# A change to a kernel

A Trainium2 kernel in raw Bass. Each change is traced through the code before it is run; then its result is given, and at the end why.

## The inputs

From the reference program:

~~~python
kernel_name = 'mk_gps_d1_gnn_r8_8e0326'
~~~

The reference program's inputs, by name, type and shape:

~~~text
x: float32 [384, 1024]
src: int32 [6528]
dst: int32 [6528]
edge_type_5: int32 [6528]
L0_gnn_edge_type_weights: float32 [4]
L0_gnn_wq: float32 [1024, 1024]
L0_gnn_bq: float32 [1024]
L0_gnn_wk: float32 [1024, 1024]
L0_gnn_bk: float32 [1024]
L0_gnn_wv: float32 [1024, 1024]
L0_gnn_bv: float32 [1024]
L0_gnn_wiq: float32 [1024, 1024]
L0_gnn_biq: float32 [1024]
L0_gnn_wik: float32 [1024, 1024]
L0_gnn_bik: float32 [1024]
L0_gnn_wiv: float32 [1024, 1024]
L0_gnn_biv: float32 [1024]
L0_gnn_wo: float32 [1024, 1024]
L0_gnn_bo: float32 [1024]
L0_mix_Wqkv: float32 [1024, 3072]
L0_mix_W1: float32 [64, 64]
L0_mix_b1: float32 [64]
L0_mix_W2: float32 [64, 1]
L0_mix_b2: float32 [1]
L0_mix_Wout: float32 [1024, 1024]
L0_mix_bout: float32 [1024]
L0_ffn_q_node_w: float32 [15, 1024]
L0_ffn_q_node_b: float32 [15]
L0_ffn_q_w1: float32 [16, 1024, 64]
L0_ffn_q_b1: float32 [16, 64]
L0_ffn_q_w2: float32 [16, 64, 1024]
L0_ffn_q_b2: float32 [16, 1024]
L0_ffn_k_node_w: float32 [15, 1024]
L0_ffn_k_node_b: float32 [15]
L0_ffn_k_w1: float32 [16, 1024, 64]
L0_ffn_k_b1: float32 [16, 64]
L0_ffn_k_w2: float32 [16, 64, 1024]
L0_ffn_k_b2: float32 [16, 1024]
L0_ffn_v_node_w: float32 [15, 1024]
L0_ffn_v_node_b: float32 [15]
L0_ffn_v_w1: float32 [16, 1024, 64]
L0_ffn_v_b1: float32 [16, 64]
L0_ffn_v_w2: float32 [16, 64, 1024]
L0_ffn_v_b2: float32 [16, 1024]
~~~

## The kernel

This version passes the check below. Parts that the changes do not touch are left out, as marked.

~~~python
from contextlib import ExitStack
import concourse.bass as bass
from concourse import mybir
F32 = mybir.dt.float32
F32R = mybir.dt.float32r
BF16 = mybir.dt.bfloat16
I32 = mybir.dt.int32
ALU = mybir.AluOpType
ACT = mybir.ActivationFunctionType
AX_X = mybir.AxisListType.X
P = 128
N = 384
D = 1024
NT = N // P
KT = D // P
MB = 256
GROUPS = D // MB
DH = 64
HG = MB // DH
# ... lines 20 to 26 left out
C_BQKV, C_BIQ, C_BIK, C_BIV, C_B1, C_MB1, C_MB2, C_ETW, C_NB = 0, 24, 32, 40, 48, 72, 73, 74, 78
C_ZERO = C_NB + 48
PP = C_ZERO + 2
U_GNN = 6 * GROUPS
U_OUT = U_GNN + 3 * GROUPS
# ... lines 32 to 44 left out
class Index:
    def __init__(self, base, it=None, step=0):
        self.base, self.it, self.step = base, it, step
    def __add__(self, k):
        return Index(self.base + k, self.it, self.step)
    def value(self, times=1, plus=0):
        fixed = self.base * times + plus
        return fixed if self.it is None else self.it * (self.step * times) + fixed
    def slot(self, k):
        assert self.step % k == 0
        return self.base % k
    def turn(self, k):
        assert self.step % k == 0
        return Index(self.base // k, self.it, self.step // k)
# ... lines 59 to 62 left out
        self.base, self.it, self.per = self.n, it, per
# ... lines 64 to 70 left out
def fill_of(n):
    late = n.base >= U_FFN
    return Index(2 * n.base + PRE + (LN_FILLS - 2 * GROUPS if late else 0), n.it, 2 * n.step)
# ... lines 74 to 77 left out
def t_gnn(g, h, t):
    return Index(T_GNN0 + 12 * g.base + 3 * h + t, g.it, 12 * g.step)
# ... lines 80 to 86 left out
def pv_gnn(g, h):
    return Index(PV_GNN0 + 4 * g.base + h, g.it, 4 * g.step)
PV_NODE = PV_GNN0 + 4 * GROUPS
PV_SEL = PV_NODE + 2
def s_of(kind, g, h, t):
    return Index((0 if kind == "mix" else 12 * GROUPS) + 12 * g.base + 3 * h + t, g.it, 12 * g.step)
# ... lines 93 to 99 left out
def program(nc, x, wstream, ecols, pp_in, table, w1m, w2m, bo, bout, nodes, b2, out):
    with ExitStack() as ctx:
# ... lines 102 to 118 left out
        T_X, T_Q, T_K, T_V = 0, KT, 2 * KT, 3 * KT
# ... lines 120 to 187 left out
        g_full = sem("g_full")
        g_hi = sem("g_hi")
        g_free = sem("g_free")
        s_full = sem("s_full")
        e_in = sem("e_in")
        e_done = sem("e_done")
# ... lines 194 to 196 left out
        o_full = sem("o_full")
# ... lines 198 to 235 left out
        def _(pool):
# ... lines 237 to 282 left out
            def split_lo(n):
                pool.wait_ge(w_hi_ready, n + 1)
                nc.gpsimd.tensor_tensor(flat(w_lo[n % 2][:, :, :]), raw[:, n % 2, :], flat(w_hi[n % 2][:, :, :]),
                                        ALU.subtract).then_inc(w_lo_pool, 1)
            def split_mix(c):
                both = slice(2 * c, 2 * c + 2)
                own.done(nc.gpsimd.tensor_copy(oTm_hi[:, both, :], o_acc[:, both, :]))
                nc.gpsimd.tensor_tensor(oTm_lo[:, both, :], o_acc[:, both, :], oTm_hi[:, both, :],
                                        ALU.subtract).then_inc(split_done, 1)
            def split_gnn(gi):
                pool.wait_ge(o_free, pv_gnn(Index(gi), HG - 1).value(1, 2))
# ... lines 294 to 305 left out
            split_lo(U_GNN + 4)
            split_mix(2)
            split_mix(3)
            for n in (U_GNN + 5, U_GNN + 7, U_GNN + 8, U_GNN + 10, U_GNN + 11):
                split_lo(n)
# ... lines 311 to 317 left out
            split_lo(U_OUT + 1)
            split_gnn(1)
            split_gnn(2)
            pool.wait_ge(g_full, fill_of(Index(U_OUT)).value())
            pool.dma_start(node_raw[:, :, :], nodes).then_inc(node_in, 16)
            pool.dma_start(b2_raw01[:, :, :], b2[:, 0:2, :]).then_inc(b2_in, 16)
            pool.wait_ge(o_free, pv_gnn(Index(GROUPS - 1), HG - 1).value(1, 2))
            pool.dma_start(b2_raw2[:, :], b2[:, 2, :]).then_inc(b2_in, 16)
            split_gnn(3)
            pool.wait_ge(e_done, 3 + S_FFN0)
            own.done(nc.gpsimd.memset(neg_leaf[:, :], -BIG))
            own.done(nc.gpsimd.affine_select(out=neg_leaf[:, :], in_=neg_leaf[:, :], compare_op=ALU.is_ge, fill=0.0,
                                             base=0, pattern=[[1, D]], channel_multiplier=-DH))
            nc.gpsimd.affine_select(out=neg_leaf[:, :], in_=neg_leaf[:, :], compare_op=ALU.is_ge, fill=0.0,
                                    base=DH - 1, pattern=[[-1, D]], channel_multiplier=DH).then_inc(leaf_ready, 1)
            nc.gpsimd.memset(nsel[:, :], 0.0).then_inc(leaf_ready, 1)
        @block.scalar
        def _(act):
# ... lines 336 to 338 left out
            def split_hi(n):
                s = n.slot(2)
                act.wait_ge(raw_in[s], n.turn(2).value(16, 16))
                if n.it is None and U_OUT + 6 <= n.base <= U_FFN:
                    act.wait_ge(wo_full, WO_END[n.base - U_OUT - 6])
                elif not (n.it is None and n.base < 2):
                    act.wait_ge(g_full, fill_of(n + -1).value())
                nc.scalar.activation(flat(w_hi[s][:, :, :]), raw[:, s, :], ACT.Copy).then_inc(w_hi_ready, 1)
            def take_T(n, hi, tile, bias, func=ACT.Identity, tiles=(0, 1)):
                for m in tiles:
# ... lines 349 to 358 left out
            def take_K(n, m, col):
                act.wait_ge(g_full, (fill_of(n) + m).value(1, 1))
                for a, r in enumerate((low, high)):
                    if col is None:
                        ins = nc.scalar.activation(k_st[r, m, a, :], g_bank[m][r, 0:N], ACT.Copy)
                    else:
                        ins = nc.scalar.activation(k_st[r, m, a, :], g_bank[m][r, 0:N], ACT.Identity,
                                                   bias=pp[r, col + m:col + m + 1])
                ins.then_inc(g_hi, 1)
            def take_Q(n, m, col):
                act.wait_ge(g_full, (fill_of(n) + m).value(1, 1))
                for to_own in (True, False):
                    for a, r in enumerate((low, high)):
                        to = r if to_own else (high, low)[a]
                        if col is None:
                            ins = nc.scalar.activation(q_st[to, m, a, :], g_bank[m][r, 0:N], ACT.Copy)
                        else:
                            ins = nc.scalar.activation(q_st[to, m, a, :], g_bank[m][r, 0:N], ACT.Identity,
                                                       bias=pp[r, col + m:col + m + 1])
                ins.then_inc(g_hi, 1)
            def take_V(n, half):
                act.wait_ge(g_full, (fill_of(n) + half).value(1, 1))
                t0, nt = (0, 2) if half == 0 else (2, 1)
                nc.scalar.activation(v_hi[:, t0:t0 + nt],
                                     g_bank[half][:, 0:nt * MB].rearrange("p (t h d) -> p t h d", h=HG, d=DH),
# ... lines 384 to 390 left out
            def take_norm(fill0, t):
                for j in range(2):
                    act.wait_ge(g_full, fill0 + 2 * t + j + 1)
                    nc.scalar.activation(act_hi[:, 4 * j:4 * j + 4, t * P:(t + 1) * P],
# ... lines 395 to 402 left out
            def exps(kind, g, h, tiles=range(NT)):
                for t in tiles:
                    q = s_of(kind, g, h, t)
                    s = q.slot(PR)
                    act.wait_ge(e_in, q.value(1, 1))
                    tile = p_ring[:, s, :]
                    if kind == "gnn":
                        ins = nc.scalar.activation(tile, tile, ACT.Exp, bias=nbias[:, s:s + 1], scale=-1.0,
                                                   accum_out=esum[:, s:s + 1])
                    else:
                        c = HG * t + h
                        ins = nc.scalar.activation(tile, s_bank[q.slot(3)][:, 0:N], ACT.Exp, bias=nbias[:, s:s + 1],
                                                   scale=alpha[:, c:c + 1], accum_out=esum[:, s:s + 1])
                    ins.then_inc(e_done, 1)
            def take_pT(tile_of, tiles=range(NT)):
                for t in tiles:
                    f = tile_of(t)
                    act.wait_ge(t_full, f.value(1, 1))
                    nc.scalar.activation(pT_hi[:, :, t * P:(t + 1) * P],
                                         t_bank[f.slot(2)][:, 0:N].rearrange("p (m n) -> p m n", n=P),
                                         ACT.Copy).then_inc(t_hi, 1)
            def take_o(g, h, o):
                act.wait_ge(o_full, o.value(1, 1))
                to, far = ((low, high), (high, low))[h % 2]
                nc.scalar.activation(o_acc[to, 2 * g.base + h // 2, :], o_bank[far, 0:N], ACT.Copy).then_inc(o_half, 1)
# ... lines 428 to 432 left out
            def tanh_row(g):
                act.wait_ge(t_full, t_mix(g, 0).value(1, 1))
                nc.scalar.activation(row_e[:, :], t_bank[0][0:HG, 0:N], ACT.Tanh, bias=halfb2[0:HG, :],
                                     scale=0.5).then_inc(t_hi, 1)
            def exp_row(g):
                act.wait_ge(row_v, g.value(2, 1))
                nc.scalar.activation(row_e[:, :], row_e[:, :], ACT.Exp, bias=rowneg[0:HG, :], scale=0.5,
                                     accum_out=rowsum[0:HG, :]).then_inc(row_a_sem, 1)
            def take_alpha(g):
                act.wait_ge(t_full, t_mix(g, 1).value(1, 1))
                nc.scalar.activation(alpha, t_bank[1][:, 0:NT * HG], ACT.Copy).then_inc(t_hi, 1)
                act.wait_ge(t_hi, t_mix(g, 1).value(1, 1))
            def take_chain(u, m):
                take_T(Index(chain_unit(u)), act_hi, Index(T_Q + 2 * u), Index(C_BQKV + 2 * u), tiles=(m,))
            split_hi(Index(U_K0))
# ... lines 448 to 455 left out
            split_hi(Index(U_A0))
# ... lines 457 to 460 left out
            for m in range(2):
                take_K(Index(U_K0), m, None)
            act.wait_ge(half_ready, 1)
            hidden(Index(0), 0)
            split_hi(Index(U_Q0))
# ... lines 466 to 470 left out
            split_hi(Index(mix_v(0)))
            take_Q(Index(U_Q0), 0, None)
            take_alpha(Index(0))
            take_Q(Index(U_Q0), 1, None)
            def head_step(g, h, n, take):
                def tile(t):
                    return t_mix(g, 2 + 3 * h + t)
                take_pT(tile, (0, 1))
                if h < HG - 1:
                    exps("mix", g, h + 1, (0,))
                take_pT(tile, (2,))
                split_hi(n + 1)
                if h < HG - 1:
                    exps("mix", g, h + 1, (1, 2))
                take(0)
                take_o(g, h, pv_mix(g, h))
            for gi in range(GROUPS):
                g = Index(gi)
                n = Index(mix_v(gi))
                more = gi < GROUPS - 1
                u = 1 + 3 * gi
                split_hi(n + 1)
                if gi:
                    exps("mix", g, 0)
                    take_V(n, 0)
                else:
                    take_V(n, 0)
                    exps("mix", g, 0)
                take_V(n, 1)
                for h in range(HG):
                    def take(m):
                        if more and h == 2:
                            take_K(n + 3, m, None)
                        elif more:
# ... lines 505 to 507 left out
                        elif h == 2:
                            take_K(n + 3, m, C_BIK)
                        else:
                            take_Q(n + 4, m, C_BIQ)
                    if (gi, h) == (2, 1):
                        act.wait_ge(table_set, 16)
                    head_step(g, h, n + (1 + h), take)
                    if more and h == HG - 1:
                        hidden(g + 1, 0)
                    take(1)
                if more:
                    hidden(g + 1, 1)
                    split_hi(n + 6)
                    tanh_row(g + 1)
                    take_Q(n + 5, 0, None)
# ... lines 523 to 558 stand in the diff
            nc.scalar.activation(flat(node_hi[:, :, :]), flat(node_raw[:, :, :]), ACT.Copy).then_inc(node_hi_ready, 1)
            split_hi(Index(U_OUT + 5))
            split_hi(Index(U_OUT + 6))
            split_hi(Index(U_OUT + 7))
            late = fill_of(Index(U_FFN)).value() - LN_FILLS
            norm(x1, 1, 0)
            norm(x1, 1, 1)
            take_norm(late, 0)
            split_hi(Index(U_FFN))
# ... lines 568 to 572 left out
            def first_linear(f, n, tile):
                split_hi(n + 1)
# ... lines 575 to 579 left out
            for f in range(3):
# ... lines 581 to 585 left out
                if f < 2:
                    with act.Fori(0, 2) as it:
                        for s in range(2):
                            n = Index(U_FFN + 8 * f + 4 + s, it, 2)
                            second_bias(f, n, bass.ds(Index(MB * s, it, 2 * MB).value(), MB))
                            split_hi(n + 1)
                            take_T(n, qf_hi if f == 0 else kf_hi, Index(2 * s, it, 4), None)
            for u in range(GROUPS):
# ... lines 594 to 596 left out
                if u < GROUPS - 1:
                    split_hi(n + 1)
                for half in range(2):
                    take_N(n, half, vf_hi, cols)
            for t in range(NT):
                q = S_FFN0 + t
                act.wait_ge(e_in, q + 1)
                nc.scalar.activation(pf_ring[:, t, :], s_bank[q % 3][:, 0:N], ACT.Exp, bias=nbias[:, t:t + 1],
                                     scale=FFN_SCALE, accum_out=esum[:, t:t + 1]).then_inc(e_done, 1)
# ... lines 606 to 611 left out
        def _(dve):
            own = Steps(dve, dve_step)
            V = nc.vector
            for c, (s, k) in enumerate(((g_free, 2), (e_done, 3), (t_free, 2), (o_free, 1))):
                V.memset(small[:, 153 + c:154 + c], 0.0).then_inc(s, k)
            def split_lo(n):
                s = n.slot(2)
                dve.wait_ge(w_hi_ready, n.value(1, 1))
                V.tensor_tensor(flat(w_lo[s][:, :, :]), raw[:, s, :], flat(w_hi[s][:, :, :]), ALU.subtract) \
                 .then_inc(w_lo_ready, 1)
            low, high = slice(0, DH), slice(DH, P)
            def g_hi_wait(f):
                late = f.base >= fill_of(Index(U_OUT)).value()
                dve.wait_ge(g_hi, (f + (-2 * GROUPS if late else 0)).value(1, 1))
            def take_T(n, hi, lo, tile, bias, tiles=(0, 1)):
                for m in tiles:
# ... lines 628 to 643 left out
            def take_V(n, half):
                g_hi_wait(fill_of(n) + half)
                t0, nt = (0, 2) if half == 0 else (2, 1)
                V.tensor_tensor(v_lo[:, t0:t0 + nt],
                                g_bank[half][:, 0:nt * MB].rearrange("p (t h d) -> p t h d", h=HG, d=DH),
                                v_hi[:, t0:t0 + nt], ALU.subtract).then_inc(g_free, 1)
            def take_K(n, m, col):
                g_hi_wait(fill_of(n) + m)
                for a, (r, other) in enumerate(((low, high), (high, low))):
                    if col is None:
                        ins = V.tensor_tensor(k_st[other, m, a, :], g_bank[m][r, 0:N], k_st[r, m, a, :], ALU.subtract)
                    else:
                        ins = V.scalar_tensor_tensor(k_st[other, m, a, :], g_bank[m][r, 0:N],
                                                     pp[r, col + m:col + m + 1], k_st[r, m, a, :],
                                                     ALU.add, ALU.subtract)
                ins.then_inc(g_free, 1)
            def take_Q(n, m, col):
                g_hi_wait(fill_of(n) + m)
                for a, r in enumerate((low, high)):
                    if col is None:
                        ins = V.tensor_tensor(q_lo[r, m, a, :], g_bank[m][r, 0:N], q_st[r, m, a, :], ALU.subtract)
                    else:
                        ins = V.scalar_tensor_tensor(q_lo[r, m, a, :], g_bank[m][r, 0:N], pp[r, col + m:col + m + 1],
                                                     q_st[r, m, a, :], ALU.add, ALU.subtract)
                ins.then_inc(g_free, 1)
            def join(g, h, o):
                dve.wait_ge(o_half, o_turn(o))
                r = (low, high)[h % 2]
                k = 2 * g.base + h // 2
                V.tensor_tensor(o_acc[r, k, :], o_bank[r, 0:N], o_acc[r, k, :], ALU.add).then_inc(o_free, 1)
# ... lines 674 to 687 left out
            def take_norm(fill0, t):
                for j in range(2):
                    g_hi_wait(Index(fill0 + 2 * t + j))
                    at = act_lo[:, 4 * j:4 * j + 4, t * P:(t + 1) * P]
                    V.tensor_tensor(at, g_bank[j][:, :].rearrange("p (k n) -> p k n", n=P),
                                    act_hi[:, 4 * j:4 * j + 4, t * P:(t + 1) * P], ALU.subtract).then_inc(g_free, 1)
            def normalise(ring, q, slot):
                dve.wait_ge(e_done, q.value(1, 4))
# ... lines 696 to 698 left out
            def maxima(kind, g, h, tiles=range(NT)):
                for t in tiles:
                    q = s_of(kind, g, h, t)
                    s = q.slot(PR)
                    dve.wait_ge(s_full, q.value(1, 1))
                    src = s_bank[q.slot(3)][:, 0:N]
                    if kind == "gnn":
                        V.memset(esum[:, s:s + 1], 0.0)
                        V.tensor_tensor_reduce(out=p_ring[:, s, :], in0=src, in1=mask8[:, t, :], scale=-ATT_SCALE,
                                               scalar=TTR_START, op0=ALU.add, op1=ALU.min,
                                               accum_out=nbias[:, s:s + 1]).then_inc(e_in, 1)
                    else:
                        c = HG * t + h
                        own.done(V.reduce_max(nbias[:, s:s + 1], src, AX_X))
                        V.tensor_tensor(nbias[:, s:s + 1], nbias[:, s:s + 1], nalpha[:, c:c + 1], ALU.mult) \
                         .then_inc(e_in, 1)
            def normals(kind, g, h, tiles=range(NT)):
                for t in tiles:
                    q = s_of(kind, g, h, t)
                    normalise(p_ring, q, q.slot(PR))
            def take_pT(tile_of, tiles=range(NT)):
                for t in tiles:
                    f = tile_of(t)
                    dve.wait_ge(t_hi, f.value(1, 1))
                    cols = slice(t * P, (t + 1) * P)
                    V.tensor_tensor(pT_lo[:, :, cols], t_bank[f.slot(2)][:, 0:N].rearrange("p (m n) -> p m n", n=P),
                                    pT_hi[:, :, cols], ALU.subtract).then_inc(t_free, 1)
# ... lines 726 to 735 left out
            def row_max(g):
                dve.wait_ge(t_hi, t_mix(g, 0).value(1, 1))
                V.reduce_max(rowneg[0:HG, :], row_e[:, :], AX_X).then_inc(t_free, 1)
                dve.wait_ge(t_free, t_mix(g, 0).value(1, 3))
                V.tensor_scalar(rowneg[0:HG, :], rowneg[0:HG, :], -0.5, None, ALU.mult).then_inc(row_v, 1)
            def row_third(g):
                dve.wait_ge(row_a_sem, g.value(1, 1))
                own.done(V.reciprocal(rowinv[0:HG, :], rowsum[0:HG, :]))
                V.tensor_scalar(row_e[:, :], row_e[:, :], rowinv[0:HG, :], ATT_SCALE, ALU.mult, ALU.mult) \
                 .then_inc(row_v, 1)
            def take_alpha(g):
                dve.wait_ge(t_hi, t_mix(g, 1).value(1, 1))
                V.tensor_scalar(nalpha, t_bank[1][:, 0:NT * HG], -1.0, None, ALU.mult).then_inc(t_free, 1)
                dve.wait_ge(t_free, t_mix(g, 1).value(1, 3))
            def take_chain(u, m):
                take_T(Index(chain_unit(u)), act_hi, act_lo, Index(T_Q + 2 * u), Index(C_BQKV + 2 * u), tiles=(m,))
            def add_bias(t):
                own.done(V.tensor_tensor(y_acc[:, t, :], y_acc[:, t, :], bo_b[:, :], ALU.add))
            def add_out(n, half):
                cols = slice((n.base - U_OUT) * MB, (n.base - U_OUT + 1) * MB)
                dve.wait_ge(g_full, (fill_of(n) + half).value(1, 1))
                t0, nt = (0, 2) if half == 0 else (2, 1)
                at = y_acc[:, t0:t0 + nt, cols]
                V.tensor_tensor(at, at, g_bank[half][:, 0:nt * MB].rearrange("p (t m) -> p t m", m=MB),
                                ALU.add).then_inc(g_free, 1)
# ... lines 761 to 765 left out
            split_lo(Index(U_K0))
# ... lines 767 to 769 left out
            V.tensor_scalar(halfb2[0:HG, :], pp[0:HG, C_MB2:C_MB2 + 1], 0.5, None, ALU.mult).then_inc(half_ready, 1)
# ... lines 771 to 776 left out
            split_lo(Index(U_A0))
# ... lines 778 to 788 left out
            take_K(Index(U_K0), 0, None)
            key_tile(3)
            take_K(Index(U_K0), 1, None)
            split_lo(Index(U_Q0))
# ... lines 793 to 798 left out
            split_lo(Index(mix_v(0)))
# ... lines 800 to 802 left out
            take_Q(Index(U_Q0), 0, None)
            take_alpha(Index(0))
            key_tile(9)
            take_Q(Index(U_Q0), 1, None)
            for c in range(10, KEY_TILES):
                key_tile(c)
            for gi in range(GROUPS):
                g = Index(gi)
                n = Index(mix_v(gi))
                more = gi < GROUPS - 1
                u = 1 + 3 * gi
                if gi == 0:
                    split_lo(n + 1)
                    take_V(n, 0)
                    maxima("mix", g, 0)
                    take_V(n, 1)
                    normals("mix", g, 0)
                else:
                    maxima("mix", g, 0)
                    split_lo(n + 1)
                    normals("mix", g, 0)
                    take_V(n, 0)
                    take_V(n, 1)
                for h in range(HG):
                    def take(m):
                        if more and h == 2:
                            take_K(n + 3, m, None)
                        elif more:
# ... lines 831 to 833 left out
                        elif h == 2:
                            take_K(n + 3, m, C_BIK)
                        else:
                            take_Q(n + 4, m, C_BIQ)
                    def tile(t):
                        return t_mix(g, 2 + 3 * h + t)
                    if (gi, h) == (3, 0):
                        dve.wait_ge(edge_out, 16 * ET)
                    take_pT(tile, (0, 1))
                    if h < HG - 1:
                        maxima("mix", g, h + 1, (0, 1))
                    take_pT(tile, (2,))
                    if h < HG - 1:
                        maxima("mix", g, h + 1, (2,))
                        normals("mix", g, h + 1, (0,))
                    split_lo(n + (2 + h))
                    take(0)
                    if h < HG - 1:
                        normals("mix", g, h + 1, (1, 2))
                    join(g, h, pv_mix(g, h))
                    take(1)
                if more:
                    row_max(g + 1)
                    split_lo(n + 6)
                    take_Q(n + 5, 0, None)
                    row_third(g + 1)
# ... lines 860 to 908 stand in the diff
                own.done(V.tensor_tensor(x1[:, t, cols], y_acc[:, t, cols], wo_bank[c][t][:, :], ALU.add))
            split_lo(Index(U_OUT + 3))
            own.done(V.tensor_tensor(bo_b[:, :], bo_b[:, :], bout_b[:, :], ALU.add))
            add_out(Index(U_OUT + 2), 0)
            split_lo(Index(U_OUT + 4))
            add_out(Index(U_OUT + 2), 1)
            add_out(Index(U_OUT + 3), 0)
            split_lo(Index(U_OUT + 5))
            add_out(Index(U_OUT + 3), 1)
            dve.wait_ge(g_free, fill_of(Index(U_OUT + 4)).value(1, 2))
# ... lines 919 to 923 left out
            split_lo(Index(U_OUT + 6))
# ... lines 925 to 929 left out
            split_lo(Index(U_OUT + 7))
# ... lines 931 to 940 left out
            split_lo(Index(U_FFN))
# ... lines 942 to 961 left out
            def first_linear(f, n, tile):
                split_lo(n + 1)
# ... lines 964 to 977 left out
            for f in range(3):
# ... lines 979 to 986 left out
                if f < 2:
                    with dve.Fori(0, 2) as it:
                        for s in range(2):
# ... lines 990 to 992 left out
                            split_lo(n + 1)
                            out_hi, out_lo = ((qf_hi, qf_lo), (kf_hi, kf_lo))[f]
                            take_T(n, out_hi, out_lo, Index(2 * s, it, 4), None)
            for u in range(GROUPS):
# ... lines 997 to 999 left out
                if u < GROUPS - 1:
                    split_lo(n + 1)
                for half in range(2):
                    take_N(n, half, vf_hi, vf_lo, cols)
            for t in range(NT):
                q = S_FFN0 + t
                dve.wait_ge(s_full, q + 1)
                own.done(V.reduce_max(nbias[:, t:t + 1], s_bank[q % 3][:, 0:N], AX_X))
                V.tensor_scalar(nbias[:, t:t + 1], nbias[:, t:t + 1], -FFN_SCALE, None, ALU.mult).then_inc(e_in, 1)
# ... lines 1009 to 1021 left out
        def _(pe):
# ... lines 1023 to 1028 left out
            def unit_ready(n):
                if n.it is None and n.base in ON_POOL:
                    pe.wait_ge(w_lo_pool, lo_turn(n.base) + 1)
                else:
                    pe.wait_ge(w_lo_ready, n.value(1, lo_turn(n.base) + 1 - n.base))
            def taken(f):
                pe.wait_ge(g_free, f.value(1, 2))
            def gemm_T(n, src_hi, src_lo, k0=0, tiles=(0, 1), after=None, halfway=None, at_start=None,
                       at_end=None, between=None):
                s = n.slot(2)
                for m in tiles:
# ... lines 1040 to 1044 left out
                    for k in range(KT):
# ... lines 1046 to 1056 left out
                        if halfway and k == (KT // 2 - 1 if not at_start else KT - 1):
                            halfway()
                        if between:
                            between(m, k)
# ... lines 1061 to 1063 left out
            def gemm_N(n, src_hi, src_lo, k0, half, after=None, halfway=None, at_end=None, between=None):
# ... lines 1065 to 1068 left out
                for t in ((0, 1), (2,))[half]:
                    out = g_bank[half][:, (t % 2) * MB:(t % 2) * MB + MB]
                    c = slice(t * P, (t + 1) * P)
                    for k in range(KT):
# ... lines 1073 to 1079 left out
                        if halfway and (k, t) == ((KT - 1, 0), (KT // 2 - 1, 2))[half]:
                            halfway()
                        if between:
                            between(t, k)
# ... lines 1084 to 1087 left out
                pe.wait_ge(ln_a, NT * n + t + 1)
                for j in range(2):
                    pe.wait_ge(g_free, fill0 + 2 * t + j + 1)
                    for k in range(4 * j, 4 * j + 4):
                        last = nc.tensor.transpose(g_bank[j][:, k % 4 * P:(k % 4 + 1) * P], nat[:, t, k * P:(k + 1) * P],
                                                   ident[:, :])
                    last.then_inc(g_full, 1)
            def head_scores(kind, g, h):
# ... lines 1096 to 1102 stand in the diff
                    mm(out, q_lo[:, m, a, c], k_st[:, m, a, :], start=False, stop=True).then_inc(s_full, 1)
            def head_T(kind, g, h, tile_of, tiles):
                for t in tiles:
                    q, f = s_of(kind, g, h, t), tile_of(t)
                    pe.wait_ge(p_ready, q.value(1, 1))
                    pe.wait_ge(t_free, f.value(1, 1))
                    for m in range(NT):
                        last = nc.tensor.transpose(t_bank[f.slot(2)][:, m * P:(m + 1) * P],
                                                   p_ring[:, q.slot(PR), m * P:(m + 1) * P], ident[:, :])
                    last.then_inc(t_full, 1)
            def head_out(h, last_tile, o):
                pe.wait_ge(t_free, last_tile.value(1, 3))
                pe.wait_ge(o_free, o.value(1, 1))
                todo = [(m, p) for m in range(NT) for p in (pT_hi, pT_lo)]
                for c, (m, p) in enumerate(todo):
                    last = mm(o_bank[:, 0:N], v_st[:, m, h, :, :].rearrange("p a d -> p (a d)"), p[:, m, :],
                              start=c == 0, stop=c == len(todo) - 1)
                last.then_inc(o_full, 1)
            def key_tiles(c):
                if c == 0:
                    pe.wait_ge(key_ready, 1)
                if c >= 3:
                    pe.wait_ge(key_free, c - 2)
                for j in range(min(4, ET - 4 * c)):
                    e = 4 * c + j
# ... lines 1128 to 1146 stand in the diff
                for c, (w, a) in enumerate(todo):
                    last = mm(o_bank[:, 0:N], w[:, (DH, 0)[a]:(DH, 0)[a] + P], k_st[:, m, a, :],
                              start=c == 0, stop=c == len(todo) - 1)
                last.then_inc(o_full, 1)
            def score_row(g):
                pe.wait_ge(o_free, pv_hid(g, 1).value(1, 2))
                pe.wait_ge(t_free, t_mix(g, 0).value(1, 1))
                for m in range(2):
                    last = mm(t_bank[0][0:HG, 0:N], w2bd[:, m, :], hid[:, m, :], start=m == 0, stop=m == 1)
                last.then_inc(t_full, 1)
            def weights_T(g):
                pe.wait_ge(row_v, g.value(2, 2))
                pe.wait_ge(t_free, t_mix(g, 1).value(1, 1))
                for t in range(NT):
                    last = mm(t_bank[1][:, t * HG:(t + 1) * HG], row_e[:, t * P:(t + 1) * P], ident[0:HG, 0:HG],
# ... lines 1162 to 1166 left out
            taken(fill_of(Index(U_K0)))
            first = Index(0)
            def in_K(m, k):
                if (m, k) in ((0, 6), (1, 2), (1, 6)):
                    key_tiles(((0, 6), (1, 2), (1, 6)).index((m, k)))
            def in_A(m, k):
                if (m, k) in ((0, 2), (0, 7), (1, 4)):
                    key_tiles(3 + ((0, 2), (0, 7), (1, 4)).index((m, k)))
                if (m, k) == (0, 4):
                    pe.wait_ge(w1_ready, 2)
                    taken(fill_of(Index(U_K0)))
                    hidden_layer(first, 0)
                if (m, k) == (1, 1):
                    taken(fill_of(Index(U_K0)) + 1)
# ... lines 1181 to 1183 left out
            def in_Q(m, k):
                if (m, k) in ((0, 2), (0, 7), (1, 4)):
                    key_tiles(6 + ((0, 2), (0, 7), (1, 4)).index((m, k)))
                if (m, k) == (1, 2):
                    weights_T(first)
# ... lines 1189 to 1191 left out
            gemm_T(Index(U_K0), act_hi, act_lo, T_X, between=in_K)
            gemm_T(Index(U_A0), act_hi, act_lo, T_X, between=in_A)
            gemm_T(Index(U_Q0), act_hi, act_lo, T_X, between=in_Q)
            for gi in range(GROUPS):
                g = Index(gi)
                n = Index(mix_v(gi))
                more = gi < GROUPS - 1
                source = [T_X] * 4 if more else [T_X, T_X, T_K, T_Q]
                if gi:
                    taken(fill_of(n + -1) + 1)
                    head_scores("mix", g, 0)
                    gemm_N(n, act_hi, act_lo, T_X, 0)
                else:
                    taken(fill_of(Index(U_Q0)) + 1)
                    gemm_N(n, act_hi, act_lo, T_X, 0, between=in_V)
                    pe.wait_ge(key_free, KEY_TILES)
                    head_scores("mix", g, 0)
                gemm_N(n, act_hi, act_lo, T_X, 1)
                for h in range(HG):
                    def tile(t):
                        return t_mix(g, 2 + 3 * h + t)
                    def first_half(m, k):
                        if k == 1 and h < HG - 1:
                            head_scores("mix", g, h + 1)
                        if k == 3:
                            head_T("mix", g, h, tile, (2,))
# ... lines 1218 to 1223 stand in the diff
                    if (gi, h) == (3, 3):
                        taken(fill_of(Index(chain_unit(3))) + 1)
                    head_T("mix", g, h, tile, (0, 1))
                    gemm_T(unit, act_hi, act_lo, source[h], tiles=(0,), between=first_half)
                    if h == 0:
                        taken(fill_of(n) + 1)
                    head_out(h, tile(2), pv_mix(g, h))
                    gemm_T(unit, act_hi, act_lo, source[h], tiles=(1,), between=second_half)
                if more:
                    def row_half(m, k):
                        if (m, k) == (0, 1):
                            taken(fill_of(n + 3) + 1)
                            hidden_layer(g + 1, 1)
                        if (m, k) == (0, 4):
                            score_row(g + 1)
                        if (m, k) == (1, 6):
# ... lines 1240 to 1265 stand in the diff
            def node_scores(c, end):
                for k in range(KT):
                    for a, b in ((node_hi, act_hi), (node_hi, act_lo), (node_lo, act_hi)):
                        last = mm(s_bank[0][0:48, c], a[:, k, :], b[:, k, c], start=k == 0 and b is act_hi and a is node_hi,
                                  stop=k == KT - 1 and a is node_lo)
                if end:
                    last.then_inc(o_full, 1)
            def wo_tile(c, kh, t, between=None):
                n = Index(U_OUT + GROUPS + 2 * c + kh)
# ... lines 1275 to 1280 left out
                for k in range(4):
# ... lines 1282 to 1286 left out
                    if between:
                        between(k)
# ... lines 1289 to 1304 left out
            wo_tile(1, 1, 2, between=first_norm).then_inc(wo_full, 1)
# ... lines 1306 to 1313 left out
            for f in range(3):
# ... lines 1315 to 1327 left out
                for u in range(GROUPS):
# ... lines 1329 to 1334 left out
                    if u:
                        gemm_T(n, act_hi, act_lo, after=leaf_mask)
                    else:
                        gemm_T(n, act_hi, act_lo, tiles=(0,), halfway=leaf_tiles, after=leaf_mask,
                               at_start=node_tiles if f == 0 else None)
                        gemm_T(n, act_hi, act_lo, tiles=(1,), after=leaf_mask)
                first = Index(U_FFN + 8 * f + 4)
                with pe.Fori(0, 2) as it:
                    for s in range(2):
                        n = first + s
                        n = Index(n.base, it, 2)
# ... lines 1346 to 1358 left out
                        if f < 2:
                            gemm_T(n, h_hi, h_lo, after=bias_T, at_end=lambda: taken(fill_of(n)))
                        else:
                            for half in range(2):
                                gemm_N(n, h_hi, h_lo, 0, half, after=bias_N, at_end=lambda: taken(fill_of(n)))
            end = fill_of(Index(UNITS))
            for t in range(NT):
                q = S_FFN0 + t
                c = slice(t * P, (t + 1) * P)
                pe.wait_ge(e_done, q + 1)
                product(s_bank[q % 3][:, 0:N], [((qf_hi[:, k, c], qf_lo[:, k, c]), (kf_hi[:, k, :], kf_lo[:, k, :]))
                                                for k in range(KT)]).then_inc(s_full, 1)
# ... lines 1371 to 1377 left out
            taken(end)
# ... lines 1379 to 1388 left out
def kernel(**inputs):
# ... lines 1390 to 1398 left out
    def rows(w):
        return np.ascontiguousarray(w.reshape(-1, P).T)
    def grouped(k, q, v):
        return [m[g] for g in range(GROUPS) for m in (k, q, v)]
    gnn = {k: arr("L0_gnn_" + k) for k in ("wq", "wk", "wv", "wiq", "wik", "wiv", "wo")}
    t = {k: units(w.T) for k, w in gnn.items()}
# ... lines 1405 to 1408 left out
    mix = {0: mk[0], U_Q0: mq[0]}
    for g in range(GROUPS):
        mix[mix_v(g)] = mv_[g]
        if g < GROUPS - 1:
            mix[mix_v(g) + 3], mix[mix_v(g) + 5] = mk[g + 1], mq[g + 1]
    for u, w in enumerate(list(t["wq"]) + list(t["wk"]) + list(t["wv"])):
        mix[chain_unit(u)] = w
    stream = [mix[n] for n in range(U_GNN)]
    stream += grouped(t["wik"], t["wiq"], t["wiv"])
    stream += list(units(arr("L0_mix_Wout"))) + list(halves(gnn["wo"].T))
# ... lines 1419 to 1436 left out
    ecols = np.stack([arr(n).reshape(ET, P).T for n in ("src", "dst", "edge_type_5")], axis=1)
# ... lines 1438 to 1451 left out
    for name, a in arrays.items():
        arrays[name] = a = np.ascontiguousarray(a)
        args[name] = nc.dram_tensor(f"{name}_dram", a.shape, mybir.dt.from_np(a.dtype), kind="ExternalInput").ap()
    args["table"] = nc.dram_tensor("edge_table", (N * N, 1), F32).ap()
    args["out"] = nc.dram_tensor("out_dram", (N, D), F32, kind="ExternalOutput").ap()
# ... lines 1457 to 1459 left out
~~~

## The check

Each version is built for the chip and then run in the instruction-level simulator with its race detector on. The run must end, and the outputs must be finite and agree with the reference within bounds. A version can fail by a data race, a semaphore race, a deadlock, NaN or inf, wrong values, a read of memory that it has not written, or a refusal by the build. The simulator fills memory that was never written with NaN and refuses most reads of bytes that still belong to an earlier tile.

## Change 1, to the kernel above

~~~diff
--- before.py
+++ after.py
@@ -523,36 +523,48 @@
                     exp_row(g + 1)
                     take_alpha(g + 1)
                     take_Q(n + 5, 1, None)
-            for gi in range(GROUPS):
-                g = Index(gi)
+            exps("gnn", Index(0), 0)
+            for gi in range(GROUPS + 1):
+                g, last = Index(gi), Index(gi - 1)
                 n = Index(U_GNN + 3 * gi + 2)
-                more = gi < GROUPS - 1
-                exps("gnn", g, 0)
+                def tile(h):
+                    return lambda t: t_gnn(g, h, t)
+                def last_tile(t):
+                    return t_gnn(last, HG - 1, t)
+                if gi:
+                    take_pT(last_tile, (0, 1))
+                    if gi < GROUPS:
+                        take_Q(n + -1, 1, C_BIQ + 2 * gi)
+                    take_pT(last_tile, (2,))
+                if gi == GROUPS:
+                    take_o(last, HG - 1, pv_gnn(last, HG - 1))
+                    break
                 split_hi(n + 1)
+                if gi:
+                    exps("gnn", g, 0)
+                    take_o(last, HG - 1, pv_gnn(last, HG - 1))
+                exps("gnn", g, 1)
                 take_V(n, 0)
-                exps("gnn", g, 1)
+                take_pT(tile(0))
                 take_V(n, 1)
+                split_hi(n + 2)
                 act.wait_ge(split_done, gi + 1)
-                take_pT(lambda t: t_gnn(g, 0, t))
+                take_o(g, 0, pv_gnn(g, 0))
+                take_pT(tile(1), (0, 1))
+                if gi < GROUPS - 1:
+                    take_K(n + 1, 0, C_BIK + 2 * (gi + 1))
+                take_pT(tile(1), (2,))
                 exps("gnn", g, 2)
-                split_hi(n + 2)
-                take_o(g, 0, pv_gnn(g, 0))
-                take_pT(lambda t: t_gnn(g, 1, t))
+                take_o(g, 1, pv_gnn(g, 1))
+                if gi < GROUPS - 1:
+                    take_K(n + 1, 1, C_BIK + 2 * (gi + 1))
+                split_hi(n + 3)
+                take_pT(tile(2), (0, 1))
                 exps("gnn", g, 3)
-                if more:
-                    act.wait_ge(s_full, s_of("gnn", g, 3, 2).value(1, 1))
-                    for m in range(2):
-                        take_K(n + 1, m, C_BIK + 2 * (gi + 1))
-                take_o(g, 1, pv_gnn(g, 1))
-                take_pT(lambda t: t_gnn(g, 2, t))
-                split_hi(n + 3)
-                if more:
+                take_pT(tile(2), (2,))
+                take_o(g, 2, pv_gnn(g, 2))
+                if gi < GROUPS - 1:
                     take_Q(n + 2, 0, C_BIQ + 2 * (gi + 1))
-                take_o(g, 2, pv_gnn(g, 2))
-                take_pT(lambda t: t_gnn(g, 3, t))
-                if more:
-                    take_Q(n + 2, 1, C_BIQ + 2 * (gi + 1))
-                take_o(g, 3, pv_gnn(g, 3))
             split_hi(Index(U_OUT + 3))
             split_hi(Index(U_OUT + 4))
             act.wait_ge(node_in, 16)
@@ -860,49 +872,60 @@
                     take_alpha(g + 1)
                     take_Q(n + 5, 1, None)
             dve.wait_ge(table_in, 16)
-            for gi in range(GROUPS):
-                g = Index(gi)
+            maxima("gnn", Index(0), 0)
+            normals("gnn", Index(0), 0)
+            for gi in range(GROUPS + 1):
+                g, last = Index(gi), Index(gi - 1)
                 n = Index(U_GNN + 3 * gi + 2)
                 more = gi < GROUPS - 1
-                maxima("gnn", g, 0)
+                def tile(h):
+                    return lambda t: t_gnn(g, h, t)
+                def last_tile(t):
+                    return t_gnn(last, HG - 1, t)
                 if gi:
-                    join(Index(gi - 1), HG - 1, pv_gnn(Index(gi - 1), HG - 1))
-                normals("gnn", g, 0)
+                    take_pT(last_tile, (0, 1))
+                    if gi < GROUPS:
+                        take_Q(n + -1, 1, C_BIQ + 2 * gi)
+                        maxima("gnn", g, 0)
+                    take_pT(last_tile, (2,))
+                if gi == GROUPS:
+                    join(last, HG - 1, pv_gnn(last, HG - 1))
+                    break
                 split_lo(n + 1)
+                if gi:
+                    normals("gnn", g, 0)
+                    join(last, HG - 1, pv_gnn(last, HG - 1))
+                maxima("gnn", g, 1)
                 take_V(n, 0)
-                maxima("gnn", g, 1)
+                take_pT(tile(0))
+                normals("gnn", g, 1)
                 take_V(n, 1)
-                normals("gnn", g, 1)
-                take_pT(lambda t: t_gnn(g, 0, t))
+                join(g, 0, pv_gnn(g, 0))
+                take_pT(tile(1), (0, 1))
                 maxima("gnn", g, 2)
-                normals("gnn", g, 2)
-                join(g, 0, pv_gnn(g, 0))
-                if not more:
+                if more:
+                    take_K(n + 1, 0, C_BIK + 2 * (gi + 1))
+                else:
                     dve.wait_ge(resid_in, 16 * (NT + 2))
                     add_out(n + 1, 0)
-                take_pT(lambda t: t_gnn(g, 1, t))
+                take_pT(tile(1), (2,))
+                normals("gnn", g, 2)
+                join(g, 1, pv_gnn(g, 1))
                 maxima("gnn", g, 3)
                 if more:
-                    for m in range(2):
-                        take_K(n + 1, m, C_BIK + 2 * (gi + 1))
+                    take_K(n + 1, 1, C_BIK + 2 * (gi + 1))
+                else:
+                    add_out(n + 1, 1)
+                take_pT(tile(2), (0, 1))
                 normals("gnn", g, 3)
-                if not more:
-                    add_out(n + 1, 1)
-                join(g, 1, pv_gnn(g, 1))
-                take_pT(lambda t: t_gnn(g, 2, t))
-                if not more:
-                    split_lo(n + 3)
+                take_pT(tile(2), (2,))
+                join(g, 2, pv_gnn(g, 2))
                 if more:
                     take_Q(n + 2, 0, C_BIQ + 2 * (gi + 1))
                 else:
+                    split_lo(n + 3)
                     add_out(n + 2, 0)
-                join(g, 2, pv_gnn(g, 2))
-                take_pT(lambda t: t_gnn(g, 3, t))
-                if more:
-                    take_Q(n + 2, 1, C_BIQ + 2 * (gi + 1))
-                else:
                     add_out(n + 2, 1)
-            join(Index(GROUPS - 1), HG - 1, pv_gnn(Index(GROUPS - 1), HG - 1))
             def add_wo(c, t):
                 dve.wait_ge(wo_full, ((2, 3, 4), (5, 6, 8))[c][t])
                 cols = slice(c * 512, (c + 1) * 512)
@@ -1096,7 +1119,10 @@
                 m, a = h // 2, h % 2
                 for t in range(NT):
                     q = s_of(kind, g, h, t)
-                    pe.wait_ge(e_done, q.value(1, 1))
+                    if kind == "mix" or (g.base, h) == (0, 0):
+                        pe.wait_ge(e_done, q.value(1, 1))
+                    else:
+                        pe.wait_ge(e_in, q.value(1, -2))
                     c = slice(t * P, (t + 1) * P)
                     out = s_bank[q.slot(3)][:, 0:N]
                     mm(out, q_st[:, m, a, c], k_st[:, m, a, :], start=True, stop=False)
@@ -1128,19 +1154,6 @@
                     last = nc.tensor.transpose(s_bank[c % 3][:, j * P:(j + 1) * P],
                                                ekey[:, e:e + 1].to_broadcast([P, P]), ident[:, :])
                 last.then_inc(key_full, 1)
-            def rest_of_group(kind, g, n, t_of, o_of, fill_tile):
-                for h in range(HG):
-                    def transposes(*tiles):
-                        head_T(kind, g, h, lambda t: t_of(h, t), tiles)
-                    def halfway():
-                        transposes(2)
-                        if h < 2:
-                            head_scores(kind, g, h + 2)
-                    transposes(0, 1)
-                    fill_tile(h, halfway)
-                    if h == 0:
-                        taken(fill_of(n + 1))
-                    head_out(h, t_of(h, 2), o_of(h))
             def hidden_layer(g, m):
                 pe.wait_ge(o_free, pv_hid(g, m).value(1, 1))
                 todo = [(w, a) for a in range(2) for w in (w1_hi, w1_lo)]
@@ -1218,6 +1231,9 @@
                     def second_half(m, k):
                         if k == 5 and more and h == HG - 1:
                             hidden_layer(g + 1, 0)
+                        if k == 6 and not more and h == HG - 1:
+                            taken(fill_of(unit) + 1)
+                            head_scores("gnn", Index(0), 0)
                     unit = n + (1 + h)
                     if (gi, h) == (3, 2):
                         taken(fill_of(Index(chain_unit(7))) + 1)
@@ -1240,26 +1256,98 @@
                             weights_T(g + 1)
                     gemm_T(n + 5, act_hi, act_lo, T_X, between=row_half)
             for gi in range(GROUPS):
-                g = Index(gi)
+                g, last = Index(gi), Index(gi - 1)
                 n = Index(U_GNN + 3 * gi + 2)
-                def next_tile(i, halfway):
-                    if gi < GROUPS - 1:
-                        gemm_T(n + (1 + i // 2), act_hi, act_lo, (T_K, T_Q)[i // 2], tiles=(i % 2,), halfway=halfway)
-                    else:
-                        gemm_N(n + (1 + i // 2), oTm_hi, oTm_lo, 0, i % 2, halfway=halfway)
-                taken(fill_of(n + -1) + 1)
-                head_scores("gnn", g, 0)
-                if gi == 0:
+                more = gi < GROUPS - 1
+                def T(h, *tiles):
+                    head_T("gnn", g, h, lambda t: t_gnn(g, h, t), tiles)
+                def last_T(*tiles):
+                    head_T("gnn", last, HG - 1, lambda t: t_gnn(last, HG - 1, t), tiles)
+                def out(h):
+                    head_out(h, t_gnn(g, h, 2), pv_gnn(g, h))
+                def in_V0(t, k):
+                    if gi and (t, k) == (0, 7):
+                        last_T(2)
+                    if (t, k) == (1, 1):
+                        head_scores("gnn", g, 1)
+                    if gi and (t, k) == (1, 5):
+                        head_out(HG - 1, t_gnn(last, HG - 1, 2), pv_gnn(last, HG - 1))
+                def in_V1(t, k):
+                    if k == 3:
+                        T(0, 2)
+                if gi:
+                    last_T(0, 1)
+                else:
                     taken(fill_of(Index(chain_unit(11))) + 1)
-                gemm_N(n, act_hi, act_lo, T_V, 0)
-                head_scores("gnn", g, 1)
-                gemm_N(n, act_hi, act_lo, T_V, 1)
-                if gi == GROUPS - 1:
+                gemm_N(n, act_hi, act_lo, T_V, 0, between=in_V0)
+                T(0, 0, 1)
+                gemm_N(n, act_hi, act_lo, T_V, 1, between=in_V1)
+                def first_out():
+                    taken(fill_of(n + 1))
+                    out(0)
+                if more:
+                    def in_K(m, k):
+                        if (m, k) == (0, 2):
+                            first_out()
+                        if (m, k) == (0, 4):
+                            T(1, 0, 1)
+                        if (m, k) == (0, 6):
+                            head_scores("gnn", g, 2)
+                        if (m, k) == (1, 0):
+                            T(1, 2)
+                        if (m, k) == (1, 4):
+                            out(1)
+                        if (m, k) == (1, 6):
+                            head_scores("gnn", g, 3)
+                    def in_Q(m, k):
+                        if (m, k) == (0, 0):
+                            T(2, 0, 1)
+                        if (m, k) == (0, 3):
+                            T(2, 2)
+                        if (m, k) == (0, 7):
+                            out(2)
+                        if (m, k) == (1, 6):
+                            taken(fill_of(n + 2) + 1)
+                            head_scores("gnn", g + 1, 0)
+                    gemm_T(n + 1, act_hi, act_lo, T_K, between=in_K)
+                    gemm_T(n + 2, act_hi, act_lo, T_Q, between=in_Q)
+                else:
+                    def in_W0(t, k):
+                        if (t, k) == (0, 3):
+                            first_out()
+                        if (t, k) == (0, 6):
+                            T(1, 0, 1)
+                        if (t, k) == (1, 1):
+                            head_scores("gnn", g, 2)
+                        if (t, k) == (1, 4):
+                            T(1, 2)
+                        if (t, k) == (2, 1):
+                            out(1)
+                        if (t, k) == (2, 6):
+                            head_scores("gnn", g, 3)
+                    def in_W1(t, k):
+                        if (t, k) == (0, 2):
+                            T(2, 0, 1)
+                        if (t, k) == (0, 6):
+                            T(2, 2)
+                        if (t, k) == (1, 2):
+                            out(2)
                     pe.wait_ge(split_done, GROUPS)
-                rest_of_group("gnn", g, n, lambda h, t: t_gnn(g, h, t), lambda h: pv_gnn(g, h), next_tile)
+                    for half in range(2):
+                        gemm_N(n + 1, oTm_hi, oTm_lo, 0, half, between=in_W0)
+                    for half in range(2):
+                        gemm_N(n + 2, oTm_hi, oTm_lo, 0, half, between=in_W1)
+            def in_W2(t, k):
+                last = Index(GROUPS - 1)
+                if (t, k) == (0, 0):
+                    head_T("gnn", last, HG - 1, lambda t: t_gnn(last, HG - 1, t), (0, 1))
+                if (t, k) == (0, 5):
+                    head_T("gnn", last, HG - 1, lambda t: t_gnn(last, HG - 1, t), (2,))
+                if (t, k) == (1, 2):
+                    head_out(HG - 1, t_gnn(last, HG - 1, 2), pv_gnn(last, HG - 1))
             for u in (2, 3):
                 for half in range(2):
-                    gemm_N(Index(U_OUT + u), oTm_hi, oTm_lo, 0, half)
+                    gemm_N(Index(U_OUT + u), oTm_hi, oTm_lo, 0, half, between=in_W2 if u == 2 else None)
             pe.wait_ge(split_done, 2 * GROUPS)
             pe.wait_ge(e_done, 3 + S_FFN0)
             ln_fill = fill_of(Index(U_FFN)).value() - LN_FILLS
~~~

### Trace

1. Hunks in order.
 - ACT: the gnn loop runs GROUPS+1 trips. Head 3's `take_pT`, `take_o` and `take_Q(...,1,...)` move into the next trip, `take_K` is split around `exps`, and `act.wait_ge(s_full, ...)` is dropped. Touches p_ring, pT_hi, q_st, k_st, o_acc.
 - DVE: the same rotation for maxima, normals, join, `take_*`, `add_out`, `split_lo`.
 - `head_scores`: gnn heads except (0,0) wait on `e_in >= q-2`.
 - `rest_of_group` is removed.
 - Mix tail: `head_scores("gnn", Index(0), 0)` enters the last gemm at k == 6.
 - PE gnn loop: scores, transposes and outputs are spread through `between` callbacks, and the tail goes into unit U_OUT+2.

2. Is `e_in >= q-2` enough to reuse `s_bank[q % 3]`? In a gnn head the bank's only reader is the DVE reduction, whose `.then_inc(e_in, 1)` brings e_in to q-2 after tile q-3. The gnn exp reads `tile`, which is p_ring, and not the bank. For q=51 the wait is 49, meaning tile 48 has been reduced. For q=48..50 the previous readers are mix exps, and the code keeps `e_done` there (49..51 with the initial 3, so exps 45..47). Only DVE increments e_in in the printed lines. The bank is safe.

3. Does p_ring lose its guard? PR is in an omitted line. The old order reduced head 1 before transposing head 0, which asks for six or more slots, so take six. DVE writes tile q after `s_full >= q+1`, so PE must have issued the transpose of q-6 before score q.
 - Head 2's scores at K (0,6) follow T(0,2) in V1.
 - Head 3's at (1,6) follow T(1,2) at (1,0).
 - The next head 0 at Q (1,6) follows T(2,2) at (0,3).
 - The next head 1 at V0 (1,1) follows `last_T(2)` at (0,7).
 The Trainium skill's tensor-engine page states that matmuls start and complete in program order, so s_full covers each. In the last group, scores 2 at (1,1) follow T(0,2), and scores 3 at (2,6) follow T(1,2) at (1,4).

4. nbias and esum slots: on DVE, normals 0 precede maxima 2, normals 1 precede maxima 3, normals 2 precede the next maxima 0, and normals 3 the next maxima 1. `normalise` waits for `e_done`, so exp q-6 has finished with both before they are rewritten.

5. With the `s_full` wait removed, can `take_K(n+1, m)` overwrite k_st under a score? m=0 holds heads 0 and 1, whose scores precede the K gemm; the take waits on g_full of K tile 0. m=1 holds heads 2 and 3; scores 3 sit at (1,6), before the tile's last matmul at k=7, and `act.wait_ge(g_full, (fill_of(n) + m).value(1, 1))` waits for that tile. PE order closes both. DVE's k_st writes follow g_hi, hence the same g_full.

6. Are operands ready when scores are early? `taken(f)` waits for f+2 with g_free starting at 2, so fills below f are taken. `taken(fill_of(n + 2) + 1)` covers Q tile 0 and, by DVE order, both K tiles: what heads 0 and 1 need. Scores 2 and 3 need Q tile 1; `first_out` runs `taken(fill_of(n + 1))` at (0,2), or (0,3) in the last group, before them. In the mix tail `unit` is 25, the first gnn Q unit, and the same form applies.

7. q_st, v and pT reuse. `take_Q(n+2,0)` comes after heads 0 and 1; tile 1 is taken next trip as `n + -1` with column `C_BIQ + 2 * gi`, the right bias. `take_V(n,0)` waits for V0's fill, and the previous group's head_out 3 sits at (1,5), before its end. Each head's transposes follow the previous head_out on PE: T(1) after out(0), T(2) after out(1), last_T after out(2), T(0) after head_out 3. So pT is not overwritten early.

8. Fill order: ACT and DVE both take V0, V1, K0, K1, Q0, and then Q1 in the next trip before V0. The last trip adds out 36 half 0, half 1, then 37 halves 0 and 1. The g_hi and g_free counts stay in fill order.

9. Can gi=0 hang? Scores (0,0) in the mix wait for DVE `take(0)`, which needs only the finished tile 0 and the split of unit 26, whose ACT wait is that unit 24 is done. Scores 1 in V0 need maxima 0. T(0) needs exps 0. ACT's `exps(...,1)` waits for maxima 1, which DVE runs before `take_V(n,0)`. T(0,2) needs one t_free from DVE `take_pT(tile(0))`, which comes before `normals(...,1)` and `take_V(n,1)`. Then out(0) follows both V takes. Scores 2 need maxima 1, and scores 3 maxima 2, which DVE does before `take_K(...,0)`. No cycle.

10. Middle trip gi=1: last_T(0,1) precedes V0; ACT and DVE take those two, then Q1, and DVE reduces head 0 (its scores were issued in Q). last_T(2) follows, scores 1 find e_in met, and head_out 3 needs only join 2. ACT then runs exps 0, `take_o`, exps 1. Every consumer follows its producer.

11. Last trip, n=35: DVE's `add_out(n + 1, 0)` waits for half 0, which contains T(1,2); that needs t_free from `take_pT(tile(1), (0, 1))`, before the add. out(1) is in half 1, after it. Scores 3 need maxima 2, done. T(2,2) in W1 needs `take_pT(tile(2), (0, 1))`, which follows `add_out(n + 1, 1)`, whose half 1 is complete. Unit 38 needs `split_lo(n + 3)`, placed after join 2 and before `add_out(n + 2, 0)`; its split_hi needs only W0 done. in_W2 finds normals 3 done. Trip 4 drains head 3 and breaks.

12. Split order: ACT covers 27..38 over the four trips, then 39. DVE covers 27, 30, 33, 36, 38; the pool covers 28, 29, 31, 32, 34, 35, 37. ACT's earlier `split_hi(n + 2)` waits only for V's completion. The `split_done` wait still precedes `take_o(g, 0, ...)`, so o_acc is protected; moving split_hi ahead of it can only help the pool.

13. Names and later banks: `out`, `in_K`, `in_Q` are rebound in the PE function after earlier uses, and `head_scores` and `gemm_N` assign their own `out`. wo_bank's placement is left out, but `split_done >= 2 * GROUPS` follows the last join, and `e_done` all exps. split_gnn's destination is unseen, yet its waits are unchanged.

14. Nothing found fails. The riskiest access is the k_st rewrite without s_full, closed by g_full from a matmul issued after scores 3. Next is p_ring reuse, closed by s_full in PE order. The remaining doubt lies in the omitted lines; the forecast is a pass.

Verdict before the run: it passes the check (chance of passing: 84 in 100).

### Result

The version passed the check.

## Why change 1 passed

A near version failed with a data race:

~~~text
RaceCondition: Single-core race (core 0)
WRITE(v_st) without proper synchronization with prior op READ(v_st) which is PE instruction #1915, but this WRITE is only synchronized with PE instructions through #1900.
Prior Instruction I-6397 :  PE Matmult out=[dt.float32@o_bank_set:[[512, 128], [1, 384]]] in=[dt.float32r@pT_lo_set+768:[[1152, 128], [1, 384]], dt.float32r@v_st_set+1024:[[1536, 128], [1, 128]]] start_tensor_calc=False stop_tensor_calc=True tile_size=(128, 128) tile_position=(0, 0)  update:S[o_full]++1
[cut]
~~~

From that version to this one:

~~~diff
--- before.py
+++ after.py
@@ -1284,5 +1284,5 @@
                 gemm_N(n, act_hi, act_lo, T_V, 1, between=in_V1)
                 def first_out():
-                    taken(fill_of(n) + 1)
+                    taken(fill_of(n + 1))
                     out(0)
                 if more:
~~~

The tightest place is head 0's output matmul, moved into the K gemm. `head_out` reads `v_st[:, m, h, :, :]` for all three m. `take_V(n, 1)` supplies m = 2 on ACT and DVE. `first_out` holds the read with `taken(fill_of(n + 1))`. `taken(f)` waits for `f.value(1, 2)` and g_free starts at 2, so fills below f are taken. As `fill_of(n + 1)` is `fill_of(n)` + 2, both V halves are in.

The near version had `taken(fill_of(n) + 1)`, one count less: half 0 only. Its `t_free` wait does not help, because DVE runs `take_pT(tile(0))` before `take_V(n, 1)`; its `o_free` wait concerns an earlier join.

The message fits. The read is at v_st+1024 and pT_lo+768, which is m = 2 at 512 and 384 per m, head 0, with `o_full` incremented. The writer is not named; likely it is `take_V(n, 1)`, synchronized through the end of V1 at #1900. The gap of 15 equals nine matmuls for k = 0 to 2 plus six in `head_out`, if each k issues three (lines left out).

The rule comes from the code's counts and the message; the Trainium skill's architecture page adds that engines synchronize only through semaphores. The view tying `v_hi` and `v_lo` to `v_st` is left out.

On a chip. No chip run of this version is shown, and a pass in the simulator leaves that open.

The trace in hindsight. The forecast was right. Step 9's "Then out(0) follows both V takes" is the deciding fact, with the wait quoted in step 6 only for Q tile 1; the last step named k_st as riskiest instead.

Step 12 is false: "waits only for V's completion"; `split_hi` also waits on `raw_in[s]`. Step 9 is false: "needs only the finished tile 0 and the split of unit 26"; DVE also passes `take_pT` and `g_hi_wait`, so ACT's take as well. Step 10 is false: "head_out 3 needs only join 2"; `head_out` also waits on `t_free` until DVE has taken head 3's last tile. Step 11 is false in the way step 12 is: "its split_hi needs only W0 done" leaves out `raw_in[s]`. None of these omissions makes a cycle in the printed lines.

Steps 3 and 4 rest on a guessed PR of six, and step 13 on unseen placements. The pass shows no race or hang in the simulator there; it does not reveal PR.

To carry over. When an output matmul is moved earlier among gemm callbacks, count its fill wait against every tile the matmul reads, including the last half, since waits on other operands need not cover it.
